# A change to a kernel

A Trainium2 kernel in raw Bass. Each change is traced through the code before it is run; then its result is given, and at the end why.

## The inputs

From the reference program:

~~~python
kernel_name = 'mk_gps_d1_gnn_r8_a2d5f0'
~~~

The reference program's inputs, by name, type and shape:

~~~text
x: float32 [1250, 512]
src: int32 [20000]
dst: int32 [20000]
L0_gnn_W1: float32 [512, 512]
L0_gnn_b1: float32 [512]
L0_gnn_W2: float32 [512, 512]
L0_gnn_b2: float32 [512]
L0_mix_Wq: float32 [512, 512]
L0_mix_Wk: float32 [512, 512]
L0_mix_Wv: float32 [512, 512]
L0_mix_W1: float32 [512, 512]
L0_mix_W2: float32 [512, 512]
L0_ffn_gate_weight: float32 [1, 512, 8]
L0_ffn_experts: float32 [8, 512, 512]
~~~

## The kernel

This version passes the check below. Parts that the changes do not touch are left out, as marked.

~~~python
from contextlib import ExitStack
import numpy as np
import concourse.bass as bass
from concourse import mybir
ALU = mybir.AluOpType
ACT = mybir.ActivationFunctionType
F32 = mybir.dt.float32
F32R = mybir.dt.float32r
BF16 = mybir.dt.bfloat16
F16 = mybir.dt.float16
I32 = mybir.dt.int32
U32 = mybir.dt.uint32
I8 = mybir.dt.int8
AX = mybir.AxisListType.X
N, D, E = 1250, 512, 20000
NE, TOPK = 8, 1250 // 8
TT = 125
NT = N // TT
C = D // 128
ET = 125
NE_T = E // ET
UN = 3
DB = 98
NB = -(-N // DB)
NPAD = NB * DB
SPANS = [(0, 4), (4, 8), (8, NB)]
EXACT = 4096.0
LN_EPS, CLIP_EPS, SINKHORN = 1e-5, 1e-6, 8
SLOT = TOPK // 2
NS = NE * 2
SHIFTS = [27, 23, 19, 15, 11, 7, 3, 0]
KB = 1024
BEHIND = ([[("context", 2 * b), ("context", 2 * b + 1)] for b in range(5)]
# ... lines 34 to 37 left out
    def use(name, banks, *read_by):
        k = turn.get(banks, 0)
        turn[banks] = k + 1
        b = banks[k % len(banks)]
        uses[name] = (b, filled[b] + 1, readers[b])
        filled[b] += 1
        readers[b] = list(read_by)
# ... lines 45 to 103 left out
def gps_block(nc, x_in, src_t, dst_t, dst_in, gW1T, gb1, gW2T, gb2, WqT, WkT, Wv, mW1, mW2T,
              gate_w, experts, out):
    plan = psum_plan()
    scratch = nc.dram_tensor("scratch", [N, 2 * D], F32).ap()
    with ExitStack() as ctx:
        base = nc.sbuf_base + (-nc.sbuf_base) % 32
        def at(name, shape, dt, off):
            return nc.alloc_sbuf_tensor_at(name, shape, dt, offset=base + int(off))
        areas = {"a": [int(162.5 * KB), 168 * KB], "b": [204 * KB, int(207.8 * KB)],
                 "c": [148 * KB, 160 * KB]}
        def small(name, shape, dt, area):
            size = int(np.prod(shape[1:])) * mybir.dt.size(dt)
            off = areas[area][0]
            areas[area][0] += size + (-size) % 32
            assert areas[area][0] <= areas[area][1], (name, areas[area])
            return at(name, shape, dt, off)
        def sem(name):
            return ctx.enter_context(nc.semaphore(name))
        X = at("X", [128, NT, D], F32, 0)
        XNH = at("XNH", [128, NT, D], F32R, 20 * KB)
        XNL = at("XNL", [128, NT, D], F32R, 40 * KB)
        H1H = at("H1H", [128, NT, D], F32R, 20 * KB)
        H1L = at("H1L", [128, NT, D], F32R, 40 * KB)
        XTH = at("XTH", [128, C, N], F32R, 60 * KB)
        XTL = at("XTL", [128, C, N], F32R, 80 * KB)
        EH = at("EH", [128, 4, D], F32R, 60 * KB)
        EL = at("EL", [128, 4, D], F32R, 68 * KB)
        TH = at("TH", [128, C, D], F32R, 60 * KB)
        TL = at("TL", [128, C, D], F32R, 68 * KB)
        QTH = at("QTH", [128, 2, C, TT + 3], F32R, 60 * KB)
        QTL = at("QTL", [128, 2, C, TT + 3], F32R, 64 * KB)
        VPH = at("VPH", [128, C, D], F32R, 76 * KB)
        VPL = at("VPL", [128, C, D], F32R, 84 * KB)
        HOT_S = at("HOT_S", [128, UN, N], BF16, 92 * KB)
        HOT_D = at("HOT_D", [128, UN, DB], BF16, 99.375 * KB)
        ZH = at("ZH", [128, C, N], F32R, 60 * KB)
        ZL = at("ZL", [128, C, N], F32R, 80 * KB)
        WKH = at("WKH", [128, C, D], F32R, 100 * KB)
        WKL = at("WKL", [128, C, D], F32R, 108 * KB)
        W1H = at("W1H", [128, C, D], F32R, 100 * KB)
        W1L = at("W1L", [128, C, D], F32R, 108 * KB)
        WVH = at("WVH", [128, C, D], F32R, 100 * KB)
        WVL = at("WVL", [128, C, D], F32R, 108 * KB)
        WQH = at("WQH", [128, C, D], F32R, 116 * KB)
        WQL = at("WQL", [128, C, D], F32R, 124 * KB)
        MPH = at("MPH", [128, C, D], F32R, 116 * KB)
        MPL = at("MPL", [128, C, D], F32R, 124 * KB)
        XF = at("XF", [128, NT, D], F32, 132 * KB)
        K = at("K", [128, NT, D], F32, 132 * KB)
        RAW_C = at("RAW_C", [128, C, D], F32, 152 * KB)
        AT = at("AT", [128, NB, NT, DB], F32R, 100 * KB)
        AL = at("AL", [128, NB, NT, DB], I8, 150 * KB)
        RAW_A = at("RAW_A", [128, C, D], F32, 168 * KB)
        RAW_B = at("RAW_B", [128, C, D], F32, 176 * KB)
        KMAX = at("KMAX", [128, D], F32, 186 * KB)
        Q = at("Q", [128, NT, D], F32, 168 * KB)
        W2H = at("W2H", [128, C, D], F32R, 188 * KB)
        W2L = at("W2L", [128, C, D], F32R, 196 * KB)
        CPH = at("CPH", [128, C, D], F32R, 188 * KB)
        CPL = at("CPL", [128, C, D], F32R, 196 * KB)
        DROW = at("DROW", [128, 2, ET], I32, 40 * KB)
        EDGE = at("EDGE", [128, 2, NE_T], I32, 41 * KB)
# ... lines 166 to 173 left out
        AC = at("AC", [128, 2, 5, DB], F32R, 184 * KB)
# ... lines 175 to 179 left out
        Y = at("Y", [128, NT, D], F32, 100 * KB)
        YT = at("YT", [128, 2, C, TT + 3], F32, 144 * KB)
        YX = at("YX", [128, 12, 2, D], F32, 60 * KB)
        FTH = at("FTH", [128, 2, C, SLOT + 2], F32R, 112 * KB)
        FTL = at("FTL", [128, 2, C, SLOT + 2], F32R, 115 * KB)
        FO = at("FO", [128, 4, D], F32, 52 * KB)
        WEH = [at(f"WEH{s}", [128, C, D], F32R, o * KB) for s, o in enumerate((20, 36, 120))]
        WEL = [at(f"WEL{s}", [128, C, D], F32R, (o + 8) * KB) for s, o in enumerate((20, 36, 120))]
        RAW_E = at("RAW_E", [128, C, D], F32, 136 * KB)
        GREP = at("GREP", [128, NT, 128], F32, 168 * KB)
        GT = at("GT", [128, N], F32, 173 * KB)
        RANK = at("RANK", [128, N], F32, 178 * KB)
        M_GT = at("M_GT", [128, N], BF16, 183 * KB)
        M_EQ = at("M_EQ", [128, N], BF16, 185.5 * KB)
        M_TIE = at("M_TIE", [128, N], BF16, 188 * KB)
        M_SEL = at("M_SEL", [128, N], BF16, 190.5 * KB)
        ROUTE = at("ROUTE", [128, NT, NS * SLOT], BF16, 168 * KB)
        ident = small("ident", [128, 128], F32, "a")
        ones = small("ones", [128, 128], F32, "a")
        tri = small("tri", [128, 128], F32, "a")
        iota = small("iota", [128, NPAD], F16, "a")
        srcf = small("srcf", [128, NE_T + UN], F32, "a")
        ndst = small("ndst", [128, NE_T + UN], F32, "a")
        diag = small("diag", [128, C, 128], F32, "b")
        ESUM = at("ESUM", [128, D], F32, 204 * KB)
        bias = at("bias", [128, D], F32, 204 * KB)
        stat = small("stat", [128, NT, 6], F32, "b")
        mv = small("mv", [128, NT, 2], F32, "b")
        rstd = small("rstd", [128, 4, NT], F32, "b")
        rmax = small("rmax", [128, NT], F32, "b")
        rsum = small("rsum", [128, 2, NT], F32, "b")
        kmt = small("kmt", [128, C], F32, "b")
        krs = small("krs", [128, 2, C], F32, "b")
        degs = small("degs", [128, NT], F32, "b")
        onesr = small("onesr", [128, 2], F32R, "b")
        odeg = small("odeg", [128, 2, NB], F32, "b")
        many = small("many", [128, 2], F32, "b")
        flag = small("flag", [128, 1], I32, "b")
        tab = small("tab", [128, 2, NB + 2], I32, "b")
        zero = small("zero", [128, TT + 3], BF16, "b")
        gw = small("gw", [128, C, NE], F32, "c")
# ... lines 221 to 238 left out
        tokv = small("tokv", [128, 3, NS], F32, "c")
        idx = small("idx", [128, 2, NS], I32, "c")
        PS = [ctx.enter_context(nc.psum_tensor(f"ps{b}", [128, 512], F32)) for b in range(8)]
        def view(name, chunks=C):
            return PS[plan[name][0]].rearrange("p (c t) -> p c t", c=chunks)
        full = [sem(f"bank_full{b}") for b in range(8)]
        ld_x = [sem(f"ld_x{n}") for n in range(5)]
        loads = {n: sem(f"ld_{n}") for n in ("edges", "w1", "w2", "wk", "wq", "wv", "b1", "b2", "g1",
                                             "g2", "gate", "exp")}
        done = {n: sem(n) for n in (
            "consts rconsts w_hi w_lo el_split dve_chain pool_chain var_ready sqrt_ready xf_ready xnh_ready "
            "xnl_ready xth_ready xtl_ready grp_ready blen_ready tab_ready mph_ready mpl_ready "
            "far_step k_stored kmax_step diag_ready rmax_ready q_exp q_ready k_shift k_exp eh_ready el_ready "
            "esum_ready krs_ready e_used xm_added vph_ready vpl_ready th_ready tl_ready cph_ready "
            "cpl_ready zero_ready adj_full adj_hi adj_lo qth_ready qtl_ready qp_added flag_in "
            "flag_ready zh_ready zl_ready ac_ready ac_used degrow_ready deg_ready t_ready h1h_ready "
            "h1l_ready x_final y_ready var2_ready sqrt2_ready yt_ready yt_used p_ready grep_ready "
            "gt_ready ind_ready prefix_ready msel_ready rowtot_ready route_ready idx_ready st_scratch "
            "st_out fth_ready ftl_ready fo_ready").split()}
        gathered = [sem(f"gathered{j}") for j in range(NS)]
        scattered = [sem(f"scattered{s}") for s in range(4)]
        hot_src = [sem(f"hot_src{s}") for s in range(UN)]
        hot_dst = [sem(f"hot_dst{s}") for s in range(UN)]
        hot_used = [sem(f"hot_used{s}") for s in range(UN)]
        splits = [(RAW_A, WKH, WKL, "wk"), (RAW_B, WQH, WQL, "wq"), (RAW_C, W2H, W2L, "w2"),
                  (RAW_C, W1H, W1L, "w1"), (RAW_C, WVH, WVL, "wv"), (RAW_G1, G1H, G1L, "g1"),
                  (RAW_G2, G2H, G2L, "g2")]
        NW = len(splits)
        order = {s[3]: n + 1 for n, s in enumerate(splits)}
        def reads(eng, name):
            eng.wait_ge(full[plan[name][0]], plan[name][1])
        block = ctx.enter_context(nc.Block())
        @block.sync
        def _(sp):
            def rows(w):
                return w.rearrange("(c p) f -> p c f", p=128)
            def tiles(a, i, n=1):
                return a[TT * i:TT * (i + n), :].rearrange("(i p) f -> p i f", p=TT)
            for n in range(5):
                sp.dma_start(X[0:TT, 2 * n:2 * n + 2, :], tiles(x_in, 2 * n, 2)).then_inc(ld_x[n], 16)
            sp.dma_start(DROW[0:NE_T // 2], dst_in).then_inc(loads["edges"], 16)
            sp.dma_start(EDGE[0:ET, 0, :], src_t).then_inc(loads["edges"], 16)
            sp.dma_start(EDGE[0:ET, 1, :], dst_t).then_inc(loads["edges"], 16)
            sp.dma_start(RAW_A[:], rows(WkT)).then_inc(loads["wk"], 16)
            sp.dma_start(RAW_B[:], rows(WqT)).then_inc(loads["wq"], 16)
# ... lines 284 to 289 left out
            sp.dma_start(RAW_G1[:], rows(gW1T)).then_inc(loads["g1"], 16)
            sp.dma_start(bias[0:TT, :], gb1.rearrange("(a f) -> a f", a=1).broadcast_to([TT, D])).then_inc(loads["b1"], 16)
            reads(sp, f"h{NT - 1}")
            sp.dma_start(RAW_G2[:], rows(gW2T)).then_inc(loads["g2"], 16)
            sp.wait_ge(done["t_ready"], NT)
            sp.dma_start(bias[0:TT, :], gb2.rearrange("(a f) -> a f", a=1).broadcast_to([TT, D])).then_inc(loads["b2"], 16)
            reads(sp, f"z2_2_{C - 1}")
            sp.dma_start(gw[:], rows(gate_w[0])).then_inc(loads["gate"], 16)
# ... lines 298 to 319 left out
        def _(pool):
            count = [0]
            def link(ins):
                count[0] += 1
                ins.then_inc(done["pool_chain"], 1)
                pool.wait_ge(done["pool_chain"], count[0])
            link(nc.gpsimd.memset(ones[:], 1.0))
            link(nc.gpsimd.affine_select(out=ident[:], in_=ones[:], pattern=[[-1, 128]], compare_op=ALU.is_equal,
                                         fill=0.0, base=0, channel_multiplier=1))
            link(nc.gpsimd.affine_select(out=tri[:], in_=ones[:], pattern=[[1, 128]], compare_op=ALU.is_gt,
                                         fill=0.0, base=0, channel_multiplier=-1))
            for n, (step, base) in enumerate(((1, 1), (-1, NE_T))):
                link(nc.gpsimd.iota(gio[:, n, :].rearrange("p (h g) -> p h g", h=2), [[step, 2], [2 * step, NE_T // 2]],
                                    base=base, channel_multiplier=0, allow_small_or_imprecise_dtypes=True))
            link(nc.gpsimd.iota(gio[:, 2, :], [[UN, NE_T]], base=0, channel_multiplier=0,
                                allow_small_or_imprecise_dtypes=True))
            link(nc.gpsimd.iota(blk[:, 0:1], [[0, 1]], base=0, channel_multiplier=DB,
                                allow_small_or_imprecise_dtypes=True))
            link(nc.gpsimd.iota(blk[:, 1:2], [[0, 1]], base=DB - 1, channel_multiplier=DB,
                                allow_small_or_imprecise_dtypes=True))
            nc.gpsimd.iota(iota[:], [[1, NPAD]], base=0, channel_multiplier=0,
                           allow_small_or_imprecise_dtypes=True).then_inc(done["consts"], 1)
            def split_lo(n, raw, hi, lo):
                pool.wait_ge(done["w_hi"], n)
                nc.gpsimd.tensor_tensor(lo[:], raw[:], hi[:].bitcast(F32), ALU.subtract).then_inc(done["w_lo"], 1)
            for i in range(NT):
                if i == 0:
                    split_lo(order["wk"], *splits[0][:3])
                    pool.wait_ge(done["tab_ready"], 1)
                if i == 3:
                    split_lo(order["wq"], *splits[1][:3])
                if i == 6:
                    split_lo(order["w2"], *splits[2][:3])
                pool.wait_ge(done["xnh_ready"], i + 1)
                nc.gpsimd.tensor_tensor(XNL[0:TT, i, :], XF[0:TT, i, :], XNH[0:TT, i, :].bitcast(F32),
                                        ALU.subtract).then_inc(done["xnl_ready"], 1)
            for n in (order["w1"], order["wv"]):
                split_lo(n, *splits[n - 1][:3])
            for i in range(NT):
                pool.wait_ge(done["k_exp"], i + 1)
                if i == 0:
                    link(nc.gpsimd.tensor_copy(ESUM[0:TT, :], K[0:TT, 0, :]))
                elif i < NT - 1:
                    link(nc.gpsimd.tensor_tensor(ESUM[0:TT, :], ESUM[0:TT, :], K[0:TT, i, :], ALU.add))
                else:
                    nc.gpsimd.tensor_tensor(ESUM[0:TT, :], ESUM[0:TT, :], K[0:TT, i, :],
                                            ALU.add).then_inc(done["esum_ready"], 1)
            split_lo(6, *splits[5][:3])
            split_lo(7, *splits[6][:3])
            reads(pool, f"z2_2_{C - 1}")
            link(nc.gpsimd.affine_select(out=blkones[:].rearrange("p (e c) -> p e c", c=16),
                                         in_=ones[:].rearrange("p (e c) -> p e c", c=16),
                                         pattern=[[-16, NE], [0, 16]], compare_op=ALU.is_ge, fill=0.0,
                                         base=0, channel_multiplier=1))
            link(nc.gpsimd.affine_select(out=blkones[:].rearrange("p (e c) -> p e c", c=16),
                                         in_=blkones[:].rearrange("p (e c) -> p e c", c=16),
                                         pattern=[[16, NE], [0, 16]], compare_op=ALU.is_ge, fill=0.0,
                                         base=15, channel_multiplier=-1))
            link(nc.gpsimd.affine_select(out=pick[:], in_=ones[:, 0:NE], pattern=[[-16, NE]],
                                         compare_op=ALU.is_equal, fill=0.0, base=0, channel_multiplier=1))
            link(nc.gpsimd.iota(cb[:, 0:1], [[0, 1]], base=0, channel_multiplier=1))
            link(nc.gpsimd.iota(e1[:], [[0, NT], [1, NE]], base=1, channel_multiplier=0,
                                allow_small_or_imprecise_dtypes=True))
            link(nc.gpsimd.iota(e156[:], [[TOPK, NE]], base=0, channel_multiplier=0,
                                allow_small_or_imprecise_dtypes=True))
            link(nc.gpsimd.memset(reset[:], 1.0))
            link(nc.gpsimd.memset(reset[:, :, 0:1], 0.0))
            nc.gpsimd.iota(tid[:, 0, :], [[TT, NT]], base=1, channel_multiplier=1).then_inc(done["rconsts"], 1)
            for e in range(3):
                split_lo(NW + e + 1, RAW_E, WEH[e], WEL[e])
            pool.wait_ge(done["st_scratch"], 2 * 16 * NT)
            pool.wait_ge(done["idx_ready"], 1)
            def gather(j):
                nc.gpsimd.indirect_dma_start(
                    out=YX[0:SLOT, j % 12].rearrange("p a f -> p (a f)"), out_offset=None, in_=scratch,
                    in_offset=bass.IndirectOffsetOnAxis(ap=idx[0:SLOT, 0, j:j + 1].bitcast(U32), axis=0)).then_inc(gathered[j], 16)
            for j in range(12):
                gather(j)
            pool.wait_ge(done["st_out"], 16 * NT)
            for j in range(NS):
                pool.wait_ge(done["fo_ready"], j + 1)
                nc.gpsimd.indirect_dma_start(
                    out=out, in_=FO[0:SLOT, j % 4, :], in_offset=None,
                    out_offset=bass.IndirectOffsetOnAxis(ap=idx[0:SLOT, 1, j:j + 1].bitcast(U32), axis=0),
                    bounds_check=N - 1, oob_is_err=False).then_inc(scattered[j % 4], 16)
                if j + 12 < NS:
                    gather(j + 12)
        @block.tensor
        def _(pe):
            def opens(name):
                for what, value in plan[name][2]:
                    pe.wait_ge(done[what], value)
                return PS[plan[name][0]]
            def closes(name, ins):
                ins.then_inc(full[plan[name][0]], 1)
            def product(name, ps, stationary, moving, chunks, between=None):
                pairs = [(a, b, c) for c in range(chunks) for a, b in ((0, 0), (0, 1), (1, 0))]
                for n, (a, b, c) in enumerate(pairs):
                    if n == 1 and between is not None:
                        between()
                    mm = pe.matmul(ps, stationary[a](c), moving[b](c), start=(n == 0), stop=(n == len(pairs) - 1))
                closes(name, mm)
            def block_of(t, f, w=128, off=0):
                return lambda c: t[:, c, f * w + off:(f + 1) * w + off]
            def rows_of(t):
                return lambda c: t[:, c, :]
# ... lines 426 to 442 left out
            def tile_product(name, i, wh, wl):
                product(name, opens(name)[0:TT, :], (block_of(XTH, i, TT), block_of(XTL, i, TT)), (rows_of(wh), rows_of(wl)), C)
# ... lines 445 to 449 left out
            for i in range(NT):
                if i == 4:
                    pe.wait_ge(done["kmax_step"], NT)
                    opens("kmt")
                    for c in range(C):
                        mm = pe.transpose(view("kmt")[:, c, 0:TT], KMAX[0:TT, 128 * c:128 * (c + 1)], ident[0:TT, 0:TT])
                    closes("kmt", mm)
                if i == 7:
                    pe.wait_ge(done["diag_ready"], 1)
                    closes("kmb", pe.matmul(opens("kmb")[0:TT, :], ones[:, 0:TT], diag[:].rearrange("p c f -> p (c f)"),
                                            start=True, stop=True))
# ... lines 461 to 472 left out
            def context(i):
                pe.wait_ge(done["el_ready"], i + 1)
                for c in range(C):
                    ps = opens(f"tt{c}") if i == 0 else PS[plan[f"tt{c}"][0]]
                    f = slice(128 * c, 128 * (c + 1))
                    pe.matmul(ps[:], XNH[0:TT, i, f], EH[0:TT, i % 4, :], start=(i == 0), stop=False)
                    pe.matmul(ps[:], XNH[0:TT, i, f], EL[0:TT, i % 4, :], start=False, stop=False)
                    mm = pe.matmul(ps[:], XNL[0:TT, i, f], EH[0:TT, i % 4, :], start=False, stop=(i == NT - 1))
                    if i == NT - 1:
                        closes(f"tt{c}", mm)
                    elif c == C - 1:
                        mm.then_inc(done["e_used"], 1)
            def values(_):
                pe.wait_ge(done["esum_ready"], 1)
                ps = opens("ks")
                for c in range(C):
                    mm = pe.matmul(ps[:, c:c + 1], ESUM[0:TT, 128 * c:128 * (c + 1)], ones[0:TT, 0:1], start=True, stop=True)
                closes("ks", mm)
                pe.wait_ge(done["tl_ready"], C)
                pe.wait_ge(done["vpl_ready"], C)
                for c in range(C):
                    product(f"cp{c}", opens(f"cp{c}")[:], (block_of(TH, c), block_of(TL, c)), (rows_of(VPH), rows_of(VPL)), C)
                turn_q(0)
            def turn_q(i):
                pe.wait_ge(done["q_ready"], i + 1)
                opens(f"qt{i}")
                for c in range(C):
                    mm = pe.transpose(view(f"qt{i}")[:, c, 0:TT], Q[0:TT, i, 128 * c:128 * (c + 1)], ident[0:TT, 0:TT])
                closes(f"qt{i}", mm)
            def attend(i):
                if i + 1 < NT:
                    turn_q(i + 1)
                pe.wait_ge(done["qtl_ready"], i + 1)
                if i == 0:
                    pe.wait_ge(done["cpl_ready"], C)
                product(f"qp{i}", opens(f"qp{i}")[0:TT, :],
                        (lambda c: QTH[:, i % 2, c, 0:TT], lambda c: QTL[:, i % 2, c, 0:TT]), (rows_of(CPH), rows_of(CPL)), C)
            for b in range(4, 8):
                opens(f"adj{b}")
            pe.wait_ge(done["tab_ready"], 1)
            pe.wait_ge(done["zero_ready"], 1)
            for s in range(UN):
                pe.sem_inc(hot_used[s], 1)
            for b in range(NB):
                if b >= 2:
                    pe.wait_ge(done["adj_hi"], b - 1)
                    pe.wait_ge(done["adj_lo"], b - 1)
                half = [PS[4 + 2 * (b % 2) + h] for h in range(2)]
                def add_zero(h, **flags):
                    return pe.matmul(half[h][0:TT, 0:5 * DB], zero[0:1, 0:TT], iota[0:1, 0:5 * DB], skip_group_check=True, **flags)
                for h in range(2):
                    add_zero(h, start=True, stop=False)
                first = pe.value_load(tab[0:1, 0, b:b + 1], min_val=0, max_val=NB * NE_T)
                end = pe.value_load(tab[0:1, 0, b + 1:b + 2], min_val=1, max_val=NB * NE_T)
                with pe.Fori(first, end) as n:
                    for s in range(UN):
                        pe.wait_ge(hot_dst[s], n + 1)
                        pe.wait_ge(hot_src[s], n + 1)
                        for k in range(NT):
                            mm = pe.matmul(half[k // 5][0:TT, (k % 5) * DB:(k % 5 + 1) * DB], HOT_S[0:ET, s, TT * k:TT * (k + 1)],
                                           HOT_D[0:ET, s, :], start=False, stop=False, skip_group_check=True)
                        mm.then_inc(hot_used[s], 1)
                for h in range(2):
                    mm = add_zero(h, start=False, stop=True)
                mm.then_inc(done["adj_full"], 1)
                for what, i in BEHIND[b]:
                    {"context": context, "values": values, "attend": attend}[what](i)
            pe.wait_ge(done["flag_in"], 1)
            closes("flag", pe.matmul(opens("flag")[0:1, 0:1], many[0:TT, 1:2], ones[0:TT, 0:1], start=True, stop=True))
            pe.wait_ge(done["flag_ready"], 1)
            large = pe.value_load(flag[0:1, 0:1], min_val=0, max_val=1)
            def aggregate(layer, hi, lo):
                for ch, (b0, b1) in enumerate(SPANS):
                    w = (b1 - b0) * DB
                    names = [f"z{layer}_{ch}_{f}" for f in range(C)] + ([f"deg{ch}"] if layer == 1 else [])
                    def operands(k, f):
                        if f == C:
                            return [onesr[0:TT, :]]
                        return [t[0:TT, k, 128 * f:128 * (f + 1)] for t in (hi, lo)]
                    def place(f):
                        return PS[plan[names[f]][0]][0:(2 if f == C else 128), 0:w]
                    for f, name in enumerate(names):
                        opens(name)
                        for n, a in enumerate(operands(0, f)):
                            pe.matmul(place(f), a, AT[0:TT, b0:b1, 0, :], start=(n == 0), stop=False)
                    with pe.If(large > 0):
                        for k in range(NT):
                            pe.wait_ge(done["ac_ready"], ((layer - 1) * 3 + ch) * NT + k + 1)
# ... lines 561 to 563 left out
                            mm.then_inc(done["ac_used"], 1)
                    with pe.Else():
                        pe.nop()
                    for f, name in enumerate(names):
# ... lines 568 to 572 left out
            def dense(name, i, wh, wl):
                product(name, opens(name)[0:TT, :], (block_of(ZH, i, TT), block_of(ZL, i, TT)), (rows_of(wh), rows_of(wl)), C)
# ... lines 575 to 589 left out
            def turn_y(i):
                pe.wait_ge(done["y_ready"], i + 1)
                opens(f"yt{i}")
                for c in range(C):
                    mm = pe.transpose(view(f"yt{i}")[:, c, 0:TT], Y[0:TT, i, 128 * c:128 * (c + 1)], ident[0:TT, 0:TT])
                closes(f"yt{i}", mm)
            def logits(i):
                pe.wait_ge(done["yt_ready"], i + 1)
                for c in range(C):
                    mm = pe.matmul(PS[plan["logits"][0]][0:TT, NE * i:NE * (i + 1)], YT[:, i % 2, c, 0:TT], gw[:, c, :],
                                   start=(c == 0), stop=(c == C - 1))
                if i == NT - 1:
                    closes("logits", mm)
                else:
                    mm.then_inc(done["yt_used"], 1)
# ... lines 605 to 659 left out
        def _(act):
            def copy(o, i, **kw):
                return nc.scalar.activation(o, i, ACT.Copy, **kw)
            def split_hi(n, raw, hi, load, value=16):
                act.wait_ge(loads[load], value)
                copy(hi[:], raw[:]).then_inc(done["w_hi"], 1)
            def split_named(name):
                n = order[name] - 1
                split_hi(n, splits[n][0], splits[n][1], name)
# ... lines 669 to 679 left out
            for i in range(NT):
# ... lines 681 to 683 left out
                ps = PS[plan[f"k{i}"][0]]
                copy(K[0:TT, i, :], ps[0:TT, :]).then_inc(done["k_stored"], 1)
            split_named("w1")
            for i in range(NT):
                ps = PS[plan[f"q{i}"][0]]
                act.wait_ge(done["rmax_ready"], i + 1)
                if i == 0:
                    act.wait_ge(done["w_lo"], order["wq"])
                nc.scalar.activation(Q[0:TT, i, :], ps[0:TT, :], ACT.Exp, bias=rmax[0:TT, i:i + 1],
                                     accum_out=rsum[0:TT, 0, i:i + 1]).then_inc(done["q_exp"], 1)
            for c in range(C):
                reads(act, f"mp{c}")
                copy(MPH[:, c, :], PS[plan[f"mp{c}"][0]][:]).then_inc(done["mph_ready"], 1)
            split_named("wv")
            for i in range(NT):
                act.wait_ge(done["k_shift"], i + 1)
                nc.scalar.activation(K[0:TT, i, :], K[0:TT, i, :], ACT.Exp).then_inc(done["k_exp"], 1)
            for c in range(C):
                reads(act, f"vp{c}")
                copy(VPH[:, c, :], PS[plan[f"vp{c}"][0]][:]).then_inc(done["vph_ready"], 1)
            def round_exp(i):
                if i < NT:
                    act.wait_ge(done["k_exp"], i + 1)
                    if i >= 4:
                        act.wait_ge(done["e_used"], i - 3)
                    copy(EH[0:TT, i % 4, :], K[0:TT, i, :]).then_inc(done["eh_ready"], 1)
            def block_counts(b):
                act.wait_ge(done["adj_full"], b + 1)
                for h in range(2):
                    src = PS[4 + 2 * (b % 2) + h][0:TT, 0:5 * DB]
                    ins = nc.scalar.activation(AT[0:TT, b, 5 * h:5 * h + 5, :].rearrange("p k d -> p (k d)"), src, ACT.Copy,
                                               accum_out=odeg[0:TT, h, b:b + 1])
                ins.then_inc(done["adj_hi"], 1)
            def round_q(i):
                reads(act, f"qt{i}")
                if i >= 2:
                    reads(act, f"qp{i - 2}")
                copy(QTH[:, i % 2, :, 0:TT], view(f"qt{i}")[:, :, 0:TT]).then_inc(done["qth_ready"], 1)
            for i in range(4):
                round_exp(i)
            act.wait_ge(done["tab_ready"], 1)
            for b in range(NB):
                first = act.value_load(tab[0:1, 0, b:b + 1], min_val=0, max_val=NB * NE_T)
                end = act.value_load(tab[0:1, 0, b + 1:b + 2], min_val=1, max_val=NB * NE_T)
                behind = act.value_load(tab[0:1, 1, b:b + 1], min_val=-UN * NB * NE_T, max_val=NE_T)
                with act.Fori(first, end) as n:
                    for s in range(UN):
                        col = nc.s_assert_within(UN * n + behind + s, 0, NE_T + UN - 1,
                                                 skip_runtime_bounds_check_because="lo + UN (n - first) < hi + UN")
                        act.wait_ge(hot_used[s], n + 1)
                        nc.scalar.activation(HOT_D[0:ET, s, :], iota[0:ET, DB * b:DB * (b + 1)], ACT.Abs,
                                             bias=ndst[0:ET, bass.ds(col, 1)]).then_inc(done["far_step"], 1)
                        act.wait_ge(done["far_step"], UN * n + s + 1)
                        nc.scalar.activation(HOT_D[0:ET, s, :], HOT_D[0:ET, s, :], ACT.Relu, scale=-1.0,
                                             bias=ones[0:ET, 0:1]).then_inc(hot_dst[s], 1)
                if b >= 1:
                    block_counts(b - 1)
                if b < 5:
                    round_exp(2 * b + 4)
                    round_exp(2 * b + 5)
                if b == 5:
                    for c in range(C):
                        reads(act, f"tt{c}")
                        copy(TH[:, c, :], PS[plan[f"tt{c}"][0]][:]).then_inc(done["th_ready"], 1)
                if b == 6:
                    act.wait_ge(done["krs_ready"], 1)
                    for c in range(C):
                        reads(act, f"cp{c}")
                        copy(CPH[:, c, :], PS[plan[f"cp{c}"][0]][:], scale=krs[:, 1, c:c + 1]).then_inc(done["cph_ready"], 1)
                    round_q(0)
                for what, i in BEHIND[b]:
                    if what == "attend" and i + 1 < NT:
                        round_q(i + 1)
            block_counts(NB - 1)
            reads(act, f"qp{NT - 1}")
            split_named("g1")
            def z_hi(layer):
                for ch, (b0, b1) in enumerate(SPANS):
                    c0, w = b0 * DB, min(b1 * DB, N) - b0 * DB
                    for f in range(C):
                        name = f"z{layer}_{ch}_{f}"
                        reads(act, name)
                        if layer == 2 and ch == f == 0:
                            reads(act, f"h{NT - 1}")
                        copy(ZH[:, f, c0:c0 + w], PS[plan[name][0]][:, 0:w]).then_inc(done["zh_ready"], 1)
            z_hi(1)
            for i in range(NT):
                act.wait_ge(done["t_ready"], i + 1)
                nc.scalar.activation(H1H[0:TT, i, :], PS[plan[f"h{i}"][0]][0:TT, :], ACT.Relu).then_inc(done["h1h_ready"], 1)
            act.wait_ge(done["w_lo"], order["g1"])
            split_named("g2")
            z_hi(2)
            def split_expert(e):
                if e >= 3:
                    reads(act, f"fo{2 * (e - 3) + 1}")
                split_hi(NW + e, RAW_E, WEH[e % 3], "exp", 16 * (e + 1))
            def copy_yt(i):
                reads(act, f"yt{i}")
                if i >= 2:
                    act.wait_ge(done["yt_used"], i - 1)
                copy(YT[:, i % 2, :, 0:TT], view(f"yt{i}")[:, :, 0:TT]).then_inc(done["yt_ready"], 1)
# ... lines 785 to 808 left out
        def _(dve):
            V = nc.vector
            count = [0]
            def link(ins):
                count[0] += 1
                ins.then_inc(done["dve_chain"], 1)
                dve.wait_ge(done["dve_chain"], count[0])
            def after(name, value):
                dve.wait_ge(done[name], value)
            def ps_of(name):
                return PS[plan[name][0]]
            t = slice(0, TT)
            def variance(w, signal):
                V.tensor_scalar(rstd[t, 0, w], mv[t, w, 1], LN_EPS, None, ALU.add).then_inc(done[signal], 1)
            def inverse_root(w):
                link(V.reciprocal(rstd[t, 2, w], rstd[t, 1, w]))
                link(V.tensor_tensor(rstd[t, 3, w], rstd[t, 2, w], rstd[t, 2, w], ALU.mult))
                link(V.tensor_tensor(rstd[t, 3, w], rstd[t, 3, w], rstd[t, 0, w], ALU.mult))
                link(V.tensor_scalar(rstd[t, 3, w], rstd[t, 3, w], -0.5, 1.5, ALU.mult, ALU.add))
                link(V.tensor_tensor(rstd[t, 2, w], rstd[t, 2, w], rstd[t, 3, w], ALU.mult))
# ... lines 829 to 842 left out
            G = NE_T // 2
            dve.wait_ge(loads["edges"], 48)
            V.tensor_reduce(grp[0:G, 0, :], DROW[0:G], AX, ALU.min)
            link(V.tensor_reduce(grp[0:G, 1, :], DROW[0:G], AX, ALU.max))
            after("consts", 1)
            V.tensor_copy(onesr[:], ones[:, 0:2])
            V.memset(zero[:], 0.0).then_inc(done["zero_ready"], 1)
            for n in range(2):
                for h in range(2):
                    ins = V.tensor_scalar(dg2[0:G, n, G * h:G * (h + 1)], ident[0:G, 0:G], grp[0:G, n, h:h + 1], None, ALU.mult)
            ins.then_inc(done["grp_ready"], 1)
            V.memset(srcf[0:ET, NE_T:NE_T + UN], -1.0)
            V.memset(ndst[0:ET, NE_T:NE_T + UN], 1.0)
            V.tensor_copy(srcf[0:ET, 0:NE_T], EDGE[0:ET, 0, :])
            V.tensor_scalar(ndst[0:ET, 0:NE_T], EDGE[0:ET, 1, :], -1.0, None, ALU.mult)
            reads(dve, "bounds")
            ps = ps_of("bounds")
            b_ = slice(0, NB)
            link(V.tensor_scalar(bw[b_, 0, :], ps[b_, 0:NE_T], blk[b_, 1:2], None, ALU.is_le))
            link(V.scalar_tensor_tensor(bw[b_, 1, :], ps[b_, NE_T:2 * NE_T], blk[b_, 0:1], bw[b_, 0, :], ALU.is_ge, ALU.mult))
            V.tensor_tensor(bw[b_, 2, :], bw[b_, 1, :], gio[b_, 0, :], ALU.mult)
            link(V.tensor_tensor(bw[b_, 3, :], bw[b_, 1, :], gio[b_, 1, :], ALU.mult))
            V.tensor_reduce(blh[b_, 2:3], bw[b_, 2, :], AX, ALU.max)
            link(V.tensor_reduce(blh[b_, 3:4], bw[b_, 3, :], AX, ALU.max))
            link(V.tensor_scalar(blh[b_, 4:5], blh[b_, 3:4], -1.0, float(NE_T), ALU.mult, ALU.add))
            link(V.tensor_scalar(blh[b_, 1:2], blh[b_, 4:5], float(NE_T - 1), None, ALU.min))
            link(V.scalar_tensor_tensor(blh[b_, 5:6], blh[b_, 1:2], 1.0, blh[b_, 2:3], ALU.add, ALU.max))
            link(V.tensor_tensor(blh[b_, 6:7], blh[b_, 5:6], blh[b_, 1:2], ALU.subtract))
            V.tensor_scalar(bw[b_, 0, :], gio[b_, 2, :], blh[b_, 6:7], None, ALU.is_lt, ALU.add,
                            accum_out=blh[b_, 0:1]).then_inc(done["blen_ready"], 1)
            for i in range(NT):
# ... lines 874 to 877 left out
            ps = ps_of("bases")
            link(V.tensor_copy(tab[0:1, 0, 0:NB + 1], ps[0:1, 0:NB + 1]))
            V.scalar_tensor_tensor(tab[0:1, 1, 0:NB], tab[0:1, 0, 0:NB], -float(UN), ps[0:1, 32:32 + NB], ALU.mult,
                                   ALU.add).then_inc(done["tab_ready"], 1)
            after("tab_ready", 1)
            for i in range(NT):
                after("k_stored", i + 1)
                ps = ps_of(f"k{i}")[0:TT, :]
                if i == 0:
                    V.tensor_copy(KMAX[0:TT, :], ps).then_inc(done["kmax_step"], 1)
                else:
                    after("kmax_step", i)
                    V.tensor_tensor(KMAX[0:TT, :], ps, KMAX[0:TT, :], ALU.max).then_inc(done["kmax_step"], 1)
            def q_scale(i):
                after("q_exp", i + 1)
                link(V.reciprocal(rsum[0:TT, 1, i:i + 1], rsum[0:TT, 0, i:i + 1]))
                V.tensor_scalar(Q[0:TT, i, :], Q[0:TT, i, :], rsum[0:TT, 1, i:i + 1], None, ALU.mult).then_inc(done["q_ready"], 1)
            def shift(i):
                if i == 0:
                    reads(dve, "kmb")
                after("k_stored", i + 1)
                V.tensor_tensor(K[0:TT, i, :], K[0:TT, i, :], ps_of("kmb")[0:TT, :], ALU.subtract).then_inc(done["k_shift"], 1)
            for i in range(NT):
                reads(dve, f"q{i}")
                V.tensor_reduce(rmax[0:TT, i:i + 1], ps_of(f"q{i}")[0:TT, :], AX, ALU.max, negate=True).then_inc(done["rmax_ready"], 1)
                if i == 3:
                    reads(dve, "kmt")
                    link(V.tensor_reduce(kmt[:], view("kmt")[:, :, 0:TT], AX, ALU.max))
                    for c in range(C):
                        ins = V.tensor_scalar(diag[:, c, :], ident[:], kmt[:, c:c + 1], None, ALU.mult)
                    ins.then_inc(done["diag_ready"], 1)
                if i >= 1:
                    q_scale(i - 1)
# ... lines 911 to 925 left out
            def exp_left(i):
                if i < NT:
                    after("eh_ready", i + 1)
                    V.tensor_tensor(EL[0:TT, i % 4, :], K[0:TT, i, :], EH[0:TT, i % 4, :].bitcast(F32), ALU.subtract).then_inc(done["el_ready"], 1)
            for i in range(4):
                exp_left(i)
            def counts_left(b):
                after("adj_hi", b + 1)
                for h in range(2):
                    src = PS[4 + 2 * (b % 2) + h][0:TT, 0:5 * DB].rearrange("p (k d) -> p k d", k=5)
                    ins = V.tensor_tensor(AL[0:TT, NB - 1 - b, 5 * h:5 * h + 5, :], src,
                                          AT[0:TT, b, 5 * h:5 * h + 5, :].bitcast(F32), ALU.subtract)
                ins.then_inc(done["adj_lo"], 1)
            def add_attention(i):
                reads(dve, f"qp{i}")
                V.tensor_tensor(X[0:TT, i, :], ps_of(f"qp{i}")[0:TT, :], X[0:TT, i, :], ALU.add).then_inc(done["qp_added"], 1)
            def q_left(i):
                after("qth_ready", i + 1)
                V.tensor_tensor(QTL[:, i % 2, :, 0:TT], view(f"qt{i}")[:, :, 0:TT], QTH[:, i % 2, :, 0:TT].bitcast(F32),
                                ALU.subtract).then_inc(done["qtl_ready"], 1)
            after("xm_added", NT)
            for b in range(NB):
                first = dve.value_load(tab[0:1, 0, b:b + 1], min_val=0, max_val=NB * NE_T)
                end = dve.value_load(tab[0:1, 0, b + 1:b + 2], min_val=1, max_val=NB * NE_T)
                behind = dve.value_load(tab[0:1, 1, b:b + 1], min_val=-UN * NB * NE_T, max_val=NE_T)
                with dve.Fori(first, end) as n:
                    for s in range(UN):
                        col = nc.s_assert_within(UN * n + behind + s, 0, NE_T + UN - 1,
                                                 skip_runtime_bounds_check_because="lo + UN (n - first) < hi + UN")
                        dve.wait_ge(hot_used[s], n + 1)
                        V.tensor_scalar(HOT_S[0:ET, s, :], iota[0:ET, 0:N], srcf[0:ET, bass.ds(col, 1)], None,
                                        ALU.is_equal).then_inc(hot_src[s], 1)
                if b >= 1:
                    counts_left(b - 1)
                if b < 5:
                    exp_left(2 * b + 4)
                    exp_left(2 * b + 5)
                if b == 5:
                    for c in range(C):
                        after("th_ready", c + 1)
                        V.tensor_tensor(TL[:, c, :], ps_of(f"tt{c}")[:], TH[:, c, :].bitcast(F32), ALU.subtract).then_inc(done["tl_ready"], 1)
                if b == 6:
                    reads(dve, "ks")
                    link(V.reciprocal(krs[:, 0, :], ps_of("ks")[:, 0:C]))
                    V.tensor_scalar(krs[:, 1, :], krs[:, 0, :], float(D) ** -0.5, None, ALU.mult).then_inc(done["krs_ready"], 1)
                    for c in range(C):
                        after("cph_ready", c + 1)
# ... lines 973 to 975 left out
                for what, i in BEHIND[b]:
                    if what == "attend":
                        if i + 1 < NT:
                            q_left(i + 1)
                        if i >= 1:
                            add_attention(i - 1)
            counts_left(NB - 1)
            add_attention(NT - 1)
            link(V.tensor_reduce(many[0:TT, 0:1], odeg[0:TT], mybir.AxisListType.XY, ALU.add))
            V.tensor_scalar(many[0:TT, 1:2], many[0:TT, 0:1], EXACT, None, ALU.is_gt).then_inc(done["flag_in"], 1)
            reads(dve, "flag")
            V.tensor_scalar(flag[0:1, 0:1], ps_of("flag")[0:1, 0:1], 0.5, None, ALU.is_gt).then_inc(done["flag_ready"], 1)
            after("flag_ready", 1)
            large = dve.value_load(flag[0:1, 0:1], min_val=0, max_val=1)
            def aggregate(layer):
                for ch, (b0, b1) in enumerate(SPANS):
                    c0, w = b0 * DB, min(b1 * DB, N) - b0 * DB
                    with dve.If(large > 0):
                        for k in range(NT):
                            n = ((layer - 1) * 3 + ch) * NT + k
# ... lines 996 to 1015 left out
            for i in range(NT + 1):
                if i < NT:
                    reads(dve, f"h{i}")
                    ps = ps_of(f"h{i}")[0:TT, :]
                    V.scalar_tensor_tensor(ps, bias[0:TT, :], degs[0:TT, i:i + 1], ps, ALU.mult, ALU.add).then_inc(done["t_ready"], 1)
                if i:
                    after("h1h_ready", i)
# ... lines 1023 to 1026 left out
            def layernorm_of(p):
                after("sqrt2_ready", p + 1)
                inverse_root(slice(2 * p, 2 * p + 2))
                for i in (2 * p, 2 * p + 1):
                    V.tensor_scalar(Y[0:TT, i, :], X[0:TT, i, :], mv[0:TT, i, 0:1], rstd[0:TT, 2, i:i + 1],
                                    ALU.subtract, ALU.mult).then_inc(done["y_ready"], 1)
# ... lines 1033 to 1062 left out
            for r, s in enumerate(SHIFTS):
                link(V.tensor_tensor(pre[:, 1:2], pre[:, 0:1], ctab[:, r:r + 1], ALU.bitwise_or))
                link(V.tensor_scalar(M_GT[:], GT[:], pre[:, 1:2].bitcast(F32), None, ALU.is_ge, ALU.add, accum_out=cnt[:, 0:1]))
                V.tensor_scalar(cnt[:, 1:2], cnt[:, 0:1], float(TOPK), None, ALU.is_ge).then_inc(done["ind_ready"], 1)
                reads(dve, f"rad{r}")
                twice = 1 if s else 2
# ... lines 1069 to 1106 left out
            for i in range(NT):
                V.tensor_scalar(ROUTE[t, i, :], iota[t, 0:NS * SLOT], slot[t, i:i + 1], None, ALU.is_equal).then_inc(done["route_ready"], 1)
            reads(dve, "slots")
            u = slice(0, SLOT)
# ... lines 1111 to 1134 left out
_OUT = ((N, D), "float32")
def kernel(**inputs):
# ... lines 1137 to 1140 left out
    def tr(name):
        return _np.ascontiguousarray(_np.asarray(inputs[name]).T)
    def edges(name):
        return _np.ascontiguousarray(_np.asarray(inputs[name]).reshape(NE_T, ET).T)
# ... lines 1145 to 1155 left out
    for name, a in host.items():
        a = _np.ascontiguousarray(a)
        arrays[f"in_{name}"] = a
        args.append(nc.dram_tensor(f"in_{name}", a.shape, _mybir.dt.from_np(a.dtype), kind="ExternalInput").ap())
    out = nc.dram_tensor("out_x", _OUT[0], _mybir.dt.float32, kind="ExternalOutput").ap()
# ... lines 1161 to 1164 left out
~~~

## The check

Each version is built for the chip and then run in the instruction-level simulator with its race detector on. The run must end, and the outputs must be finite and agree with the reference within bounds. A version can fail by a data race, a semaphore race, a deadlock, NaN or inf, wrong values, a read of memory that it has not written, or a refusal by the build. The simulator fills memory that was never written with NaN and refuses most reads of bytes that still belong to an earlier tile.

## Change 1, to the kernel above

~~~diff
--- before.py
+++ after.py
@@ -199,7 +199,7 @@
         tri = small("tri", [128, 128], F32, "a")
         iota = small("iota", [128, NPAD], F16, "a")
         srcf = small("srcf", [128, NE_T + UN], F32, "a")
-        ndst = small("ndst", [128, NE_T + UN], F32, "a")
+        dstf = small("dstf", [128, NE_T + UN], F32, "a")
         diag = small("diag", [128, C, 128], F32, "b")
         ESUM = at("ESUM", [128, D], F32, 204 * KB)
         bias = at("bias", [128, D], F32, 204 * KB)
@@ -248,7 +248,7 @@
         done = {n: sem(n) for n in (
             "consts rconsts w_hi w_lo el_split dve_chain pool_chain var_ready sqrt_ready xf_ready xnh_ready "
             "xnl_ready xth_ready xtl_ready grp_ready blen_ready tab_ready mph_ready mpl_ready "
-            "far_step k_stored kmax_step diag_ready rmax_ready q_exp q_ready k_shift k_exp eh_ready el_ready "
+            "k_stored kmax_step diag_ready rmax_ready q_exp q_ready k_shift k_exp eh_ready el_ready "
             "esum_ready krs_ready e_used xm_added vph_ready vpl_ready th_ready tl_ready cph_ready "
             "cpl_ready zero_ready adj_full adj_hi adj_lo qth_ready qtl_ready qp_added flag_in "
             "flag_ready zh_ready zl_ready ac_ready ac_used degrow_ready deg_ready t_ready h1h_ready "
@@ -257,8 +257,7 @@
             "st_out fth_ready ftl_ready fo_ready").split()}
         gathered = [sem(f"gathered{j}") for j in range(NS)]
         scattered = [sem(f"scattered{s}") for s in range(4)]
-        hot_src = [sem(f"hot_src{s}") for s in range(UN)]
-        hot_dst = [sem(f"hot_dst{s}") for s in range(UN)]
+        hot = [sem(f"hot{s}") for s in range(UN)]
         hot_used = [sem(f"hot_used{s}") for s in range(UN)]
         splits = [(RAW_A, WKH, WKL, "wk"), (RAW_B, WQH, WQL, "wq"), (RAW_C, W2H, W2L, "w2"),
                   (RAW_C, W1H, W1L, "w1"), (RAW_C, WVH, WVL, "wv"), (RAW_G1, G1H, G1L, "g1"),
@@ -355,7 +354,7 @@
                                         ALU.subtract).then_inc(done["xnl_ready"], 1)
             for n in (order["w1"], order["wv"]):
                 split_lo(n, *splits[n - 1][:3])
-            for i in range(NT):
+            def add_exp(i):
                 pool.wait_ge(done["k_exp"], i + 1)
                 if i == 0:
                     link(nc.gpsimd.tensor_copy(ESUM[0:TT, :], K[0:TT, 0, :]))
@@ -364,6 +363,8 @@
                 else:
                     nc.gpsimd.tensor_tensor(ESUM[0:TT, :], ESUM[0:TT, :], K[0:TT, i, :],
                                             ALU.add).then_inc(done["esum_ready"], 1)
+            for i in range(NT):
+                add_exp(i)
             split_lo(6, *splits[5][:3])
             split_lo(7, *splits[6][:3])
             reads(pool, f"z2_2_{C - 1}")
@@ -526,8 +527,7 @@
                 end = pe.value_load(tab[0:1, 0, b + 1:b + 2], min_val=1, max_val=NB * NE_T)
                 with pe.Fori(first, end) as n:
                     for s in range(UN):
-                        pe.wait_ge(hot_dst[s], n + 1)
-                        pe.wait_ge(hot_src[s], n + 1)
+                        pe.wait_ge(hot[s], n + 1)
                         for k in range(NT):
                             mm = pe.matmul(half[k // 5][0:TT, (k % 5) * DB:(k % 5 + 1) * DB], HOT_S[0:ET, s, TT * k:TT * (k + 1)],
                                            HOT_D[0:ET, s, :], start=False, stop=False, skip_group_check=True)
@@ -721,27 +721,14 @@
                 copy(QTH[:, i % 2, :, 0:TT], view(f"qt{i}")[:, :, 0:TT]).then_inc(done["qth_ready"], 1)
             for i in range(4):
                 round_exp(i)
-            act.wait_ge(done["tab_ready"], 1)
             for b in range(NB):
-                first = act.value_load(tab[0:1, 0, b:b + 1], min_val=0, max_val=NB * NE_T)
-                end = act.value_load(tab[0:1, 0, b + 1:b + 2], min_val=1, max_val=NB * NE_T)
-                behind = act.value_load(tab[0:1, 1, b:b + 1], min_val=-UN * NB * NE_T, max_val=NE_T)
-                with act.Fori(first, end) as n:
-                    for s in range(UN):
-                        col = nc.s_assert_within(UN * n + behind + s, 0, NE_T + UN - 1,
-                                                 skip_runtime_bounds_check_because="lo + UN (n - first) < hi + UN")
-                        act.wait_ge(hot_used[s], n + 1)
-                        nc.scalar.activation(HOT_D[0:ET, s, :], iota[0:ET, DB * b:DB * (b + 1)], ACT.Abs,
-                                             bias=ndst[0:ET, bass.ds(col, 1)]).then_inc(done["far_step"], 1)
-                        act.wait_ge(done["far_step"], UN * n + s + 1)
-                        nc.scalar.activation(HOT_D[0:ET, s, :], HOT_D[0:ET, s, :], ACT.Relu, scale=-1.0,
-                                             bias=ones[0:ET, 0:1]).then_inc(hot_dst[s], 1)
                 if b >= 1:
                     block_counts(b - 1)
                 if b < 5:
                     round_exp(2 * b + 4)
                     round_exp(2 * b + 5)
                 if b == 5:
+                    reads(act, f"tt{C - 1}")
                     for c in range(C):
                         reads(act, f"tt{c}")
                         copy(TH[:, c, :], PS[plan[f"tt{c}"][0]][:]).then_inc(done["th_ready"], 1)
@@ -852,9 +839,9 @@
                     ins = V.tensor_scalar(dg2[0:G, n, G * h:G * (h + 1)], ident[0:G, 0:G], grp[0:G, n, h:h + 1], None, ALU.mult)
             ins.then_inc(done["grp_ready"], 1)
             V.memset(srcf[0:ET, NE_T:NE_T + UN], -1.0)
-            V.memset(ndst[0:ET, NE_T:NE_T + UN], 1.0)
+            V.memset(dstf[0:ET, NE_T:NE_T + UN], -1.0)
             V.tensor_copy(srcf[0:ET, 0:NE_T], EDGE[0:ET, 0, :])
-            V.tensor_scalar(ndst[0:ET, 0:NE_T], EDGE[0:ET, 1, :], -1.0, None, ALU.mult)
+            V.tensor_copy(dstf[0:ET, 0:NE_T], EDGE[0:ET, 1, :])
             reads(dve, "bounds")
             ps = ps_of("bounds")
             b_ = slice(0, NB)
@@ -953,8 +940,10 @@
                         col = nc.s_assert_within(UN * n + behind + s, 0, NE_T + UN - 1,
                                                  skip_runtime_bounds_check_because="lo + UN (n - first) < hi + UN")
                         dve.wait_ge(hot_used[s], n + 1)
+                        V.tensor_scalar(HOT_D[0:ET, s, :], iota[0:ET, DB * b:DB * (b + 1)], dstf[0:ET, bass.ds(col, 1)], None,
+                                        ALU.is_equal)
                         V.tensor_scalar(HOT_S[0:ET, s, :], iota[0:ET, 0:N], srcf[0:ET, bass.ds(col, 1)], None,
-                                        ALU.is_equal).then_inc(hot_src[s], 1)
+                                        ALU.is_equal).then_inc(hot[s], 1)
                 if b >= 1:
                     counts_left(b - 1)
                 if b < 5:
~~~

### Trace

1. The diff, hunk by hunk.
- `ndst` becomes `dstf`, with the same shape, dtype and place in area "a".
- Semaphore `far_step` goes.
- `hot_src` and `hot_dst` merge into `hot[s]`, s = 0..2.
- Pool: the ESUM loop body becomes `add_exp(i)`, called for i = 0..9.
- PE: the two waits per slot become `pe.wait_ge(hot[s], n + 1)`.
- ACT: loses `wait_ge(done["tab_ready"], 1)`, three value loads and the whole Fori that wrote HOT_D, with its waits on `hot_used` and `far_step`. At b == 5 it gains `reads(act, f"tt{C - 1}")`.
- DVE: `dstf` is filled with dst and a pad of -1.
- DVE: the Fori writes HOT_D before HOT_S, and only the HOT_S write increments `hot[s]`.

2. Names and space. `dstf` is [128, 163] F32, as `ndst` was, so no later offset moves. Every printed use of `ndst`, `far_step`, `hot_src` and `hot_dst` is replaced. The Pool rewrite calls the same instructions in the same order, and nothing binds late: `add_exp` takes i as an argument.

3. Values of HOT_D. The old form was relu(1 - |iota - dst|), which is 1 where they are equal and 0 otherwise for integers. The new form is `is_equal` between `iota[0:ET, DB*b:DB*(b+1)]` and a column of `dstf`. For b = 12 the slice is 1176:1274, inside NPAD = 13*98 = 1274. F16 holds integers to 2048 exactly. Pad columns 160..162 hold -1, which no iota value equals. The result is the same 0/1 in BF16.

4. Operand legality. The added `tensor_scalar` has an F16 SBUF input, an F32 [125,1] pointer scalar at register offset `col`, and BF16 SBUF output. The next line uses these kinds already with `srcf`. All start at partition 0, and there is only one tensor input, so the two-input quadrant hazard does not arise.

5. First read of `dstf`. DVE writes both ranges before `reads(dve, "bounds")`. Is a same-engine read safe without a wait at once? The Trainium skill's Vector page says pipeline flushing alone does not make read-after-write safe. Here many `link` calls follow those writes; each waits for completion of a later DVE instruction. The load of EDGE is covered by `dve.wait_ge(loads["edges"], 48)`.

6. Does `hot[s]` also cover HOT_D? The increment sits on the HOT_S write, and HOT_D is the instruction before it on the same engine. The Trainium skill's PSUM page calls VectorE's queue strict FIFO and says an engine-attached update fires on completion. The kernel leans on the same ordering for `dg2`: four writes, one `ins.then_inc(done["grp_ready"], 1)`. HOT_S has 1250 columns against 98, so the last writer is also the longer one. Nothing in HOT_S reads HOT_D.

7. Slot reuse. PE's initial `sem_inc` puts `hot_used[s]` at 1.
- n = 0: DVE passes `hot_used[s] >= 1`, writes both buffers, and `hot[s]` goes to 1; PE passes `hot[s] >= 1`, and its tenth matmul raises `hot_used[s]` to 2.
- n = 1: DVE needs 2, so PE has finished reading both HOT_D and HOT_S of that slot.
- The last trip has the same form. Each trip adds one, and n runs on across blocks, so wait values match. One engine increments `hot[s]`.

8. First write of HOT_D and the earlier tenant. HOT_D starts at 99.375 KB = 101760 and takes 3*98*2 = 588 bytes, ending at 102348, below WVH at 102400. XTL occupies 81920 to 101920, so bytes 101760..101919 overlap its last tile's tokens in chunk 3. HOT_S ends at 94208 + 7500 = 101708 and overlaps the same tile's earlier tokens. The writer moved from ACT to DVE, which has `after("xm_added", NT)` before the blocks, and PE's `opens(f"adj{b}")` before `sem_inc`. PE's product lines and the plan are partly unseen, but HOT_S over the same tile is held by these guards on the same engine.

9. What did ACT lose by dropping `hot_used` waits? They paced ACT behind PE. The places in reused memory that it writes:
- AT: `block_counts(b)` waits `adj_full >= b + 1`, raised by PE after its work in block b. AT blocks are 3920 bytes; K starts 32768 bytes in, so block 8 is the first to touch it. Pool's ESUM reads of K are joined by PE at `values` through `esum_ready`; DVE's reads through `el_ready`. Both precede PE's ninth block if `values` stands behind block 6, as the b == 6 reads of `ks` indicate.
- EH: `round_exp` still waits `e_used >= i - 3`.
- TH: see step 10.
- CPH: waits `krs_ready` and each cp bank; W2's PE reads are earlier.
- QTH: TH's readers end before `qt0` closes, since PE issues `turn_q(0)` after the cp products.

10. TH over EH. TH is 60..68 KB, exactly the four EH slots. Copying TH[:, 0] after only tt0 closes could overwrite EH slot 0 (tile 8) while tt1..tt3 still read tile 9 in slot 1 and TH[:, 1] comes next. Formerly the hot loop of b = 5 held ACT until PE had moved on. Does a line now hold it? `reads(act, f"tt{C - 1}")` waits for tt3, the last context product, before the first copy. MATMULs complete in program order, so tt0..tt2 and both slots are finished. DVE's TL over EL follows `th_ready`, so it inherits this.

11. Removed `tab_ready` on ACT. Its remaining block work reads no `tab`, `ndst`, `iota` or `ones`. Nothing printed there depends on it.

12. Deadlock. For block b, DVE needs PE to reach b. PE needs `adj_hi`, `adj_lo >= b - 1`, supplied in iteration b - 1 by `block_counts(b-2)` and `counts_left(b-2)`, each placed before the exp work.
- b = 2: contexts 2 and 3 behind block 1 need `el_ready` 4, already given by the first four `exp_left`.
- b = 5: TH waits tt3, closed behind block 4; no block-5 work is needed.
- b = 6: ACT waits `krs_ready` from DVE, after DVE's hot loop; PE block 6 needs `adj_hi` 5 from ACT iteration 5. `counts_left(5)` needs `block_counts(5)`, which ACT does before `krs_ready`.
- b = 12: DVE's `counts_left(11)` is matched by ACT's `block_counts(11)`.
ACT running ahead only removes an edge; no cycle forms.

13. Weighing. No fault was followed to a failure. The riskiest new accesses are ACT's TH writes over EH now that pacing is gone, closed by `reads(act, f"tt{C - 1}")`, and HOT_D's coverage by a later DVE increment, closed by in-order completion and the `hot_used` wait. Residual doubt is in the omitted plan lines. The forecast is a pass.

Verdict before the run: it passes the check (chance of passing: 90 in 100).

### Result

The version passed the check.

## Why change 1 passed

A near version read memory that it had not written, or went out of bounds:

~~~text
RuntimeError: Attempt to read data for sbuf tensor EH_56 (id: 13) accessed memory that's potentially conflicting with
  - TH_58 (line 111, 
~~~

From that version to this one:

~~~diff
--- before.py
+++ after.py
@@ -729,4 +729,5 @@
                     round_exp(2 * b + 5)
                 if b == 5:
+                    reads(act, f"tt{C - 1}")
                     for c in range(C):
                         reads(act, f"tt{c}")
~~~

The weak point is ACT's write of `TH` at `b == 5`. `TH` and `EH` both start at 60 KB, and each has four 2 KB pieces, so `TH[:, 1]` is the `EH` slot that tile 9 uses (`i % 4` is 1). `context(9)` reads that slot for all four chunks, and each chunk closes its own bank `tt{c}`. Waiting chunk by chunk would let ACT write `TH[:, 1]` once `tt1` closed, with the matmuls of `tt2` and `tt3` still to read the slot. `TH[:, 0]` only covers tile 8, already used.

The added `reads(act, f"tt{C - 1}")` waits for the last bank before any copy. The Trainium skill's TensorE page says matmuls complete in program order, so every read of `EH` is then over. The near version lacks only this line, and its message reports an `EH` read meeting `TH`; that the slot was tile 9's is likely, since the message names no chunk.

In the passing kernel the same copies stood behind ACT's hot loop of block 5. From that block's second trip, `act.wait_ge(hot_used[s], n + 1)` needs a block 5 matmul, which PE issues after `context(9)`. `block_counts(4)` gives no such cover: `adj_full` is raised before `context(8)` and `context(9)`. The rule, that bytes may be overwritten only after their last read, comes from the code and the message.

The trace in hindsight. The forecast was right. Step 10 decided it: it matched `TH` to the four `EH` slots, saw that the removed loop had paced ACT, and named the line that replaces it. Step 9 leaned on a left-out part of `BEHIND`: where `values` stands was inferred from the `ks` read at `b == 6`. Step 8 leaned on partly unseen product lines and the plan. The pass settles both doubts for the simulator run, along with `hot[s]` standing for both `HOT_D` and `HOT_S` there; a chip run is not run.

To carry over. When a loop is moved off an engine, list the waits it carried and check each later write of that engine into reused memory; where several result banks share one operand, the overwrite has to be ordered behind the last matmul that reads it, as by the wait on the last bank; the wait on an earlier chunk's own bank is not enough.
